# A change to a kernel

A Trainium2 kernel in raw Bass. Each change is traced through the code before it is run; then its result is given, and at the end why.

## The inputs

From the reference program:

~~~python
kernel_name = 'mk_seq_postln_d1_jaxref_r8_99b0c4'
~~~

The reference program's inputs, by name, type and shape:

~~~text
L0_attn_input_embeds: bfloat16 [8, 256, 128]
L0_attn_Wq: bfloat16 [1024, 128]
L0_attn_bq: bfloat16 [1024]
L0_attn_Wk: bfloat16 [1024, 128]
L0_attn_bk: bfloat16 [1024]
L0_attn_Wv: bfloat16 [1024, 128]
L0_attn_bv: bfloat16 [1024]
L0_attn_Wo: bfloat16 [128, 1024]
L0_attn_bo: bfloat16 [128]
L0_ffn_gate_w: float32 [128, 8]
L0_ffn_w1: float32 [8, 128, 64]
L0_ffn_b1: float32 [8, 64]
L0_ffn_w2: float32 [8, 64, 128]
L0_ffn_b2: float32 [8, 128]
~~~

## The kernel

This version passes the check below. Parts that the changes do not touch are left out, as marked.

~~~python
from contextlib import ExitStack
import concourse.bass as bass
import numpy as np
from concourse import mybir
ALU = mybir.AluOpType
ACT = mybir.ActivationFunctionType
BF16 = mybir.dt.bfloat16
F32 = mybir.dt.float32
U32 = mybir.dt.uint32
AX_X = mybir.AxisListType.X
P = 128
S = 256
HID = 128
NH = 16
DH = 64
NB = 8
TOK = NB * S
UH = 8
UNITS = NB * NH // UH
QT = S // P
EXPERTS = 8
EH = 64
NE = EXPERTS * EH // P
TC = 512
TT = TC // P
TILES = TOK // P
ROPE_BASE = 10000.0
EPS = 1e-5
EARLY = 3
M_ROW = 64
ROPE_DMAS = 8
TWO_ONES = 0x3F803F80
def columns(parts):
    at, first = {}, 0
    for name, width in parts:
        at[name] = (first, first + width)
        first += width
    return at, first
PACK_B, COLS_B = columns([("wv", NH * DH), ("wqk1", 2 * 4 * P), ("wqk01", 4 * P), ("cos", S), ("sin", S),
                          ("wqk00", 4 * P), ("bqk", 16), ("xT0", S), ("xT1", TOK - S), ("wo", 8 * HID), ("bv", 8),
                          ("bo", HID), ("ident", P)])
PACK_F, COLS_F = columns([("w1", EXPERTS * EH), ("gate_w", EXPERTS), ("b1", NE), ("w2", NE * HID), ("b2", HID),
                          ("expert_id", EXPERTS)])
def postln_block(nc, packed_b, packed_f, expert_of, out):
    with ExitStack() as ctx:
        def sb(name, shape, dt):
            return ctx.enter_context(nc.sbuf_tensor(name, shape, dt))
        def sem(name):
            return ctx.enter_context(nc.semaphore(name))
        in_b = sb("in_b", [P, COLS_B], BF16)
        in_f = sb("in_f", [P, COLS_F], F32)
        def part_b(name):
            return in_b[:, PACK_B[name][0]:PACK_B[name][1]]
        def part_f(name):
            return in_f[:, PACK_F[name][0]:PACK_F[name][1]]
# ... lines 56 to 76 left out
        roped = sb("roped", [P, 2, 2, 2, 2, S], BF16)
# ... lines 78 to 105 left out
        exp_of = sb("exp_of", [24, NE, P], BF16)
# ... lines 107 to 133 left out
        def bank(name):
            return ctx.enter_context(nc.psum_tensor(name, [P, 512], F32))
        ps_s = [bank(f"ps_s{i}") for i in range(2)]
# ... lines 137 to 144 left out
        in_late = sem("in_late")
# ... lines 146 to 159 left out
        rope_ready = sem("rope_ready")
# ... lines 161 to 164 left out
        s_ready = sem("s_ready")
        max_done = sem("max_done")
# ... lines 167 to 194 left out
        LN_STEPS = 4
        G_STEPS = 16
        X1_TURNS = [(0, 8), (8, 4), (12, 4)]
        X1_BANK = (1, 0, 1)
        ROUTED = [(0, TILES - TT), (TILES - TT, TT)]
        PIECES = [(TT * tc, TT) for tc in range(TOK // TC - 1)] + [(TILES - TT, TT // 2), (TILES - TT // 2, TT // 2)]
        PIECE_BANKS = [ps_o[0], ps_o[1], ps_o[0], ps_o[1], ps_m[1]]
        LAST = NB - 1
        Z_STEPS = 4
        def maxima_at(T, i):
            u, h = (T + 1, EARLY + i) if i < UH - EARLY else (T + 2, i - (UH - EARLY))
            return [(u, h)] if 0 <= u < UNITS else []
        block = ctx.enter_context(nc.Block())
        def need(eng, s, value):
            if isinstance(value, int) and value <= 0:
                return
            eng.wait_ge(s, value)
        def run(eng, slot):
            for T in range(UNITS + 1):
                slot(T, 0)
        def n(it, per_unit, units, more=0):
            return it * (4 * per_unit) + (per_unit * units + more)
        def has(T):
            return dict(attend=0 <= T < UNITS, maxima=0 <= T + 1 < UNITS, value=0 <= T + 2 < UNITS,
                        rotate=0 <= T + 3 < UNITS, project=0 <= T + 4 < UNITS, close=T in range(2, UNITS, 2))
        @block.sync
        def _(sp):
            first, end = PACK_B["wqk00"][0], PACK_B["xT0"][1]
            second = PACK_B["wqk01"][0]
            sp.dma_start(in_b[:, first:end], packed_b[:, first:end]).then_inc(in_first, 16)
            sp.dma_start(in_b[:, 0:second], packed_b[:, 0:second]).then_inc(in_second, 16)
            sp.dma_start(in_b[:, end:COLS_B], packed_b[:, end:COLS_B]).then_inc(in_rest, 16)
            def maxima_row(u):
                sp.wait_ge(mT_ready, u + 1)
                if u == 0:
                    sp.wait_ge(pad_ready, 4)
                    sp.wait_ge(pool_pad, 4)
                sp.dma_start(qk[M_ROW:M_ROW + 1, u % 4, 0], mT_sb[:, u % 2, :]).then_inc(m_in[u % 2], 16)
            def regroup(u):
                sp.wait_ge(rope_ready, 2 * u + 2)
                for g in range(4):
                    for half in range(2):
                        sp.dma_start(qk[32 * half:32 * half + 32, u % 4, :, g],
                                     roped[32 * g:32 * g + 32, u % 2, half]).then_inc(qk_in[u % 4], 16)
            def slot(T, it):
                s = has(T)
                if s["maxima"]:
                    maxima_row(T + 1)
                if s["rotate"]:
                    regroup(T + 3)
            regroup(0)
            maxima_row(0)
            regroup(1)
            regroup(2)
            sp.dma_start(in_f[:], packed_f).then_inc(in_late, 16)
            sp.dma_start(exp_of[:], expert_of).then_inc(in_late, 16)
            run(sp, slot)
            for p, (first, count) in enumerate(PIECES):
                sp.wait_ge(y_out, p + 1)
                sp.dma_start(out[:, first:first + count, :], y_sb[:, p % 2, 0:count]).then_inc(stored[p % 2], 16)
            for i in range(2):
                sp.wait_ge(stored[i], 16 * len(PIECES[i::2]))
        @block.tensor
        def _(pe):
            read_out = [None, None]
            def take(i, reader, value):
                if read_out[i] is not None:
                    pe.wait_ge(*read_out[i])
                read_out[i] = (reader, value)
            pe.wait_ge(in_first, 16)
            def project(u, g, a, it):
                take(1 - a, raw_ready, n(it, 4, u, 2 * g + a + 1))
                if u == 0 and g == 1:
                    pe.wait_ge(in_table, 16)
                tok = (u // 2) * S
                for half in range(2):
                    mm = nc.tensor.matmul(ps_m[1 - a][:, half * S:half * S + S], wqk[u % 2][g][:, a, half, :],
                                          xT_sb[:, tok:tok + S], start=True, stop=True)
                mm.then_inc(proj_ready, 1)
            def value(u, c, it):
                take(c, v_ready, n(it, 2, u, c + 1))
                tok = (u // 2) * S + (u % 2) * P
                nc.tensor.matmul(ps_m[c][:], xT_sb[:, tok:tok + P], wv_sb[:, c * 512:c * 512 + 512],
                                 start=True, stop=True).then_inc(v_proj, 1)
            def maxima(u, h, it):
                if u == 1:
                    pe.wait_ge(rope_ready, 4)
                    need(pe, max_done, UH + h - 1)
                    rows = roped[32 * (h % 4):32 * (h % 4) + 32]
                    for t in range(QT):
                        for half in range(2):
                            mm = nc.tensor.matmul(ps_s[h % 2][:, t * S:t * S + S],
                                                  rows[:, u, half, 0, h // 4, t * P:t * P + P],
                                                  rows[:, u, half, 1, h // 4, :],
                                                  start=(half == 0), stop=(half == 1))
                    mm.then_inc(s_ready, 1)
                    return
                if h == 0:
                    need(pe, qk_in[u % 4], it * (16 * ROPE_DMAS) + 16 * ROPE_DMAS * (u // 4 + 1))
                need(pe, max_done, n(it, UH, u, h - 1))
                for t in range(QT):
                    mm = nc.tensor.matmul(ps_s[h % 2][:, t * S:t * S + S],
                                          qk[0:DH, u % 4, 0, h % 4, h // 4, t * P:t * P + P],
                                          qk[0:DH, u % 4, 1, h % 4, h // 4, :], start=True, stop=True)
                mm.then_inc(s_ready, 1)
            def first_maxima(heads):
                pe.wait_ge(rope_ready, 1 + heads[0] // 4)
                if heads[0] >= 4:
                    pe.wait_ge(max_done, heads[-1] - 3)
                for t in range(QT):
                    for half in range(2):
                        for h in heads:
                            rows = roped[32 * (h % 4):32 * (h % 4) + 32]
                            mm = nc.tensor.matmul(first_banks[h % 4][:, t * S:t * S + S],
                                                  rows[:, 0, half, 0, h // 4, t * P:t * P + P],
                                                  rows[:, 0, half, 1, h // 4, :],
                                                  start=(half == 0), stop=(half == 1))
                            if t == QT - 1 and half == 1:
                                mm.then_inc(s_ready, 1)
            def turn_maxima(u, it):
                take(1, mT_ready, n(it, 1, u, 1))
                pe.wait_ge(max_done, n(it, UH, u, UH))
                nc.tensor.transpose(ps_m[1][0:UH * QT, 0:P // 2].bitcast(BF16),
                                    row_max[:, u % 2].rearrange("p g j t -> p (g j t)"),
                                    id_sb[:]).then_inc(mT_psum, 1)
            def scores(u, h, it):
                if h == 0:
                    need(pe, m_in[u % 2], it * 32 + 16 * (u // 2 + 1))
                if u == 0 and h == 0:
                    pe.wait_ge(max_done, UH)
                need(pe, exp_done, n(it, UH, u, h - 1))
                for c in range(QT):
                    mm = nc.tensor.matmul(ps_t[h % 2][:, c * S:c * S + S],
                                          qk[:, u % 4, 1, h % 4, h // 4, c * P:c * P + P],
                                          qk[:, u % 4, 0, h % 4, h // 4, :], start=True, stop=True)
                mm.then_inc(t_ready, 1)
            def times_v(u, h, it):
                pe.wait_ge(exp_done, n(it, UH, u, h + 1))
                if h == 0:
                    pe.wait_ge(v_ready, n(it, 2, 2 * (u // 2), 4))
                if h % 2 == 0:
                    need(pe, norm_done, n(it, 4, u, h // 2 - 1))
                head = UH * (u % 2) + h
                for t in range(QT):
                    for c in range(QT):
                        col = (DH + 1) * (2 * (h % 2) + t)
                        mm = nc.tensor.matmul(ps_o[(h // 2) % 2][:, col:col + DH + 1],
                                              probs[:, h % 4, c, t * P:t * P + P],
                                              v_sb[:, (u // 2) % 2, c, head, :],
                                              start=(c == 0), stop=(c == QT - 1))
                mm.then_inc(pv_done, 1)
            def turn_o(b, t, it):
                take(t, oT_ready, it * 4 + 2 * b + t + 1)
                pe.wait_ge(norm_done, n(it, 4, 2 * b, 8))
                for c in range(8):
                    mm = nc.tensor.transpose(ps_m[t][:, 64 * c:64 * c + 64].bitcast(BF16),
                                             o_sb[:, b % 2, t, 2 * c:2 * c + 2, :].rearrange("p h d -> p (h d)"),
                                             id_sb[:])
                mm.then_inc(oT_psum, 1)
            def out_proj(b, it):
                take(0, ln_step, LN_STEPS * b + 4)
                pe.wait_ge(oT_ready, 2 * b + 2)
                if b == 0:
                    pe.wait_ge(bias_step, 5)
                for t in range(QT):
                    y = ps_m[0][:, t * HID:t * HID + HID]
                    tok = b * S + t * P
                    nc.tensor.matmul(y, row_share[:], bias_p[:], start=True, stop=False)
                    nc.tensor.matmul(y, xT_sb[:, tok:tok + P], id_sb[:], start=False, stop=False)
                    for c in range(8):
                        mm = nc.tensor.matmul(y, oT_sb[:, t, c, :], wo_sb[:, c, :], start=False, stop=(c == 7))
                mm.then_inc(wo_done, 1)
            def biases():
                pe.wait_ge(bv_ready, 1)
                take(0, bias_read, 1)
                nc.tensor.matmul(ps_m[0][:, 0:HID], ones_row[:], bo_sb[:], start=True, stop=False)
                for c in range(8):
                    mm = nc.tensor.matmul(ps_m[0][:, 0:HID], bv_rep[:, c, :], wo_sb[:, c, :],
                                          start=False, stop=(c == 7))
                mm.then_inc(bias_ready, 1)
            def turn_x1(i):
                first, count = X1_TURNS[i]
                take(X1_BANK[i], x1T_ready, i + 1)
                pe.wait_ge(ln_step, LN_STEPS * ((first + count) // QT))
                for t in range(count):
                    mm = nc.tensor.transpose(ps_m[X1_BANK[i]][:, 64 * t:64 * t + 64].bitcast(BF16),
                                             x1[:, first + t, :], id_sb[:])
                mm.then_inc(x1T_psum, 1)
            def logits(r):
                take(0, g_step, G_STEPS * r + 2)
                pe.wait_ge(x1T_ready, 2 + r)
                pe.wait_ge(split_step, 5)
                first, count = ROUTED[r]
                for t in range(count):
                    for part in range(3):
                        mm = nc.tensor.matmul(ps_m[0][:, t * EXPERTS:(t + 1) * EXPERTS],
                                              x1T[:, (first + t) * P:(first + t) * P + P],
                                              g_p[:, part, :], start=(part == 0), stop=(part == 2))
                mm.then_inc(logits_ready, 1)
            def turn_weights(i):
                bank, first, count = ((0, 0, 8), (1, 8, 4), (0, 12, 4))[i]
                take(bank, wtT_ready, i + 1)
                pe.wait_ge(g_step, G_STEPS * (1 + i // 2))
                for t in range(count):
                    mm = nc.tensor.transpose(ps_m[bank][0:24, 64 * t:64 * t + 64].bitcast(BF16),
                                             wt_p[:, first + t].rearrange("p a e -> p (a e)"), id_sb[:])
                mm.then_inc(wtT_psum, 1)
            def hidden(k):
                tc, c = k // NE, k % NE
                if k == 0:
                    pe.wait_ge(max_done, UNITS * UH)
                    pe.wait_ge(split_step, 10)
                if c == 0 and tc in (0, 2, 3):
                    pe.wait_ge(x1T_ready, max(tc, 1))
                need(pe, gelu_done, k - 1)
                for part in range(3):
                    mm = nc.tensor.matmul(ps_s[k % 2][:], w1_p[:, part, c * P:c * P + P],
                                          x1T[:, tc * TC:tc * TC + TC], start=(part == 0), stop=(part == 2))
                mm.then_inc(h_ready, 1)
            def spread_weights(k):
                tc, c = k // NE, k % NE
                if k == 0:
                    pe.wait_ge(exp_done, UNITS * UH)
                need(pe, hs_ready, k - 1)
                nc.tensor.matmul(ps_t[k % 2][:], exp_of[:, c, :], wtT[:, tc * TC:tc * TC + TC],
                                 start=True, stop=True).then_inc(w_ready, 1)
            def experts_out(tc, t):
# ... lines 422 to 435 left out
                if TT * tc + t + 1 in [first + count for first, count in PIECES]:
                    mm.then_inc(y_ready, 1)
            def slot(T, it):
                s = has(T)
                b = (T - 2) // 2
                def find_scores(i):
                    for u, h in maxima_at(T, i):
                        maxima(u, h, it)
# ... lines 444 to 446 left out
                if T == 13:
                    turn_x1(0)
                if s["project"]:
                    project(T + 4, 0, 0, it)
                if T == 14:
                    logits(0)
                if T >= 1:
                    times_v(T - 1, 6, it)
                find_scores(1)
                if s["attend"]:
                    scores(T, 1, it)
                if s["project"]:
                    project(T + 4, 0, 1, it)
                    project(T + 4, 1, 0, it)
                if T >= 1:
                    times_v(T - 1, 7, it)
                find_scores(2)
                if T == 15:
                    hidden(0)
                if s["attend"]:
                    scores(T, 2, it)
                if s["project"]:
                    project(T + 4, 1, 1, it)
                if s["attend"]:
                    times_v(T, 0, it)
                find_scores(3)
                if s["attend"]:
                    scores(T, 3, it)
                if s["close"]:
                    turn_o(b, 0, it)
# ... lines 477 to 479 left out
                if s["attend"]:
                    times_v(T, 1, it)
                find_scores(4)
                if T == 15:
                    turn_weights(0)
                if s["attend"]:
                    scores(T, 4, it)
                if T == 15:
                    turn_weights(1)
                if s["attend"]:
                    times_v(T, 2, it)
                if s["value"]:
                    value(T + 2, 0, it)
                    value(T + 2, 1, it)
                find_scores(5)
                if s["attend"]:
                    scores(T, 5, it)
                if s["maxima"]:
                    turn_maxima(T + 1, it)
                if T == 15:
                    hidden(1)
                if s["attend"]:
                    times_v(T, 3, it)
                find_scores(6)
                if s["close"]:
                    out_proj(b, it)
                if s["attend"]:
                    scores(T, 6, it)
                if T == 0:
                    biases()
                if s["attend"]:
                    times_v(T, 4, it)
                find_scores(7)
                if s["attend"]:
                    scores(T, 7, it)
                    times_v(T, 5, it)
            for i in range(4):
                project(0, i // 2, i % 2, 0)
            pe.wait_ge(in_second, 16)
            first_maxima([0, 1, 2, 3])
            project(1, 0, 0, 0)
            project(1, 0, 1, 0)
            first_maxima([4, 5])
            project(1, 1, 0, 0)
            first_maxima([6, 7])
            project(1, 1, 1, 0)
            pe.wait_ge(in_rest, 16)
            turn_maxima(0, 0)
            for i in range(4):
                project(2, i // 2, i % 2, 0)
            for c in range(4):
                value(c // 2, c % 2, 0)
            for h in range(EARLY):
                maxima(1, h, 0)
            for i in range(4):
                project(3, i // 2, i % 2, 0)
            run(pe, slot)
            turn_o(LAST, 0, 0)
            turn_o(LAST, 1, 0)
            pe.wait_ge(wtT_ready, 2)
            pe.wait_ge(split_step, 15)
            for k in range(NE * TOK // TC):
                if k >= 2:
                    hidden(k)
                if k == 3 * NE:
# ... lines 545 to 559 left out
        def _(act):
# ... lines 561 to 564 left out
            act.wait_ge(consts_ready, 1)
            def read_proj(u, g, a, it):
                act.wait_ge(proj_ready, n(it, 4, u, 2 * g + a + 1))
                if g == 0 and a == 0 and 2 <= u < 5:
                    act.wait_ge(rope_ready, 2 * (u - 2) + 2)
                if g == 0 and a == 0 and u >= 5:
                    act.wait_ge(products_ready, u - 4)
                for half in range(2):
                    chunk = 4 * (u % 2) + 2 * g + half
                    last = nc.scalar.activation(raw[:, u % 2, g, a, half, :], ps_m[1 - a][:, half * S:half * S + S],
                                                ACT.Identity, bias=bqk[:, a, chunk:chunk + 1])
                last.then_inc(raw_ready, 1)
            def read_value(u, c, it):
                act.wait_ge(v_proj, n(it, 2, u, c + 1))
                nc.scalar.copy(v_sb[:, (u // 2) % 2, u % 2, UH * c:UH * c + UH, 0:DH],
                               ps_m[c][:].rearrange("p (h d) -> p h d", d=DH)).then_inc(v_ready, 1)
            def read_oT(b, t, it):
                act.wait_ge(oT_psum, it * 4 + 2 * b + t + 1)
                nc.scalar.copy(oT_sb[:, t].rearrange("p c s -> p (c s)"), ps_m[t][:].bitcast(BF16)).then_inc(oT_ready, 1)
            def exp(u, h, it):
                act.wait_ge(t_ready, n(it, UH, u, h + 1))
                need(act, pv_done, n(it, UH, u, h - 3))
                nc.scalar.activation(probs[:, h % 4].rearrange("p c s -> p (c s)"), ps_t[h % 2][:], ACT.Exp,
                                     scale=DH ** -0.5).then_inc(exp_done, 1)
            def gate_exp(r):
                act.wait_ge(g_step, G_STEPS * r + 2)
                first, count = ROUTED[r]
                nc.scalar.activation(g_e[:, first:first + count], g_sh[:, first:first + count], ACT.Exp).then_inc(g_exp, 1)
            def repeat_bv():
                act.wait_ge(in_rest, 16)
                nc.scalar.copy(bv_rep[:], bv_sb[:].unsqueeze(2).broadcast_to([P, 8, P])).then_inc(bv_ready, 1)
            def read_bias():
                act.wait_ge(bias_ready, 1)
                nc.scalar.copy(bias[:], ps_m[0][:, 0:HID]).then_inc(bias_read, 1)
            def slot(T, it):
                s = has(T)
                if s["attend"]:
                    exp(T, 0, it)
                if T == 14:
                    gate_exp(0)
                if s["project"]:
                    read_proj(T + 4, 0, 0, it)
                if s["attend"]:
                    exp(T, 1, it)
                if s["project"]:
                    read_proj(T + 4, 0, 1, it)
                    read_proj(T + 4, 1, 0, it)
                    read_proj(T + 4, 1, 1, it)
                if s["attend"]:
                    exp(T, 2, it)
                if s["attend"]:
                    exp(T, 3, it)
                if s["close"]:
                    read_oT((T - 2) // 2, 0, it)
                    read_oT((T - 2) // 2, 1, it)
                if s["attend"]:
                    exp(T, 4, it)
                if s["value"]:
                    read_value(T + 2, 0, it)
                    read_value(T + 2, 1, it)
                if s["attend"]:
                    exp(T, 5, it)
                if s["attend"]:
                    exp(T, 6, it)
                if T == 0:
                    read_bias()
                if s["attend"]:
                    exp(T, 7, it)
            for u in range(3):
                for i in range(4):
                    read_proj(u, i // 2, i % 2, 0)
            for c in range(4):
                read_value(c // 2, c % 2, 0)
            for i in range(4):
                read_proj(3, i // 2, i % 2, 0)
            repeat_bv()
            run(act, slot)
            act.wait_ge(in_late, 2 * 16)
            for k in range(NE * TOK // TC):
                act.wait_ge(h_ready, k + 1)
                need(act, hs_ready, k - 2)
                nc.scalar.activation(hg[:, k % 3, :], ps_s[k % 2][:], ACT.Gelu,
                                     bias=b1_sb[:, k % NE:k % NE + 1]).then_inc(gelu_done, 1)
                if k < 2:
                    read_oT(LAST, k, 0)
                if k == 7:
                    gate_exp(1)
        @block.gpsimd
        def _(pool):
            splits = [0]
            def step(ins):
                splits[0] += 1
                ins.then_inc(split_step, 1)
                pool.wait_ge(split_step, splits[0])
            def split(whole, rest, parts):
                step(nc.gpsimd.tensor_copy(parts(0), whole))
                step(nc.gpsimd.tensor_tensor(rest, whole, parts(0), ALU.subtract))
                step(nc.gpsimd.tensor_copy(parts(1), rest))
                step(nc.gpsimd.tensor_tensor(rest, rest, parts(1), ALU.subtract))
                step(nc.gpsimd.tensor_copy(parts(2), rest))
            def products(u, piece):
                g, by, table = piece // 2, (by_cos, by_sin)[piece % 2], (cos_sb, sin_sb)[piece % 2]
                if piece == 0:
                    pool.wait_ge(rope_ready, 2 * u)
                    pool.wait_ge(raw_ready, 4 * u + 4)
                last = nc.gpsimd.tensor_tensor(by[:, g].rearrange("p a h s -> p (a h) s"),
                                               raw[:, u % 2, g].rearrange("p a h s -> p (a h) s"),
                                               table[:].unsqueeze(1).broadcast_to([P, 4, S]), ALU.mult)
                if piece == 3:
                    last.then_inc(products_ready, 1)
            def inverse_deviation(b):
                pool.wait_ge(ln_step, LN_STEPS * b + 3)
                nc.gpsimd.tensor_tensor(rs1[:], ve1[:], mhalf[:, 0:QT], ALU.pow).then_inc(rs1_ready, 1)
            def split_bias():
                pool.wait_ge(bias_read, 1)
                nc.gpsimd.tensor_copy(bias_p[:], bias[:]).then_inc(bias_step, 1)
                pool.wait_ge(bias_step, 1)
                nc.gpsimd.tensor_tensor(bias_r[64:P], bias[64:P], bias_p[64:P], ALU.subtract).then_inc(bias_step, 1)
                pool.wait_ge(bias_step, 2)
                nc.gpsimd.tensor_copy(bias_p[64:P], bias_r[64:P]).then_inc(bias_step, 1)
                pool.wait_ge(bias_step, 3)
                nc.gpsimd.tensor_tensor(bias_r[96:P], bias_r[96:P], bias_p[96:P], ALU.subtract).then_inc(bias_step, 1)
                pool.wait_ge(bias_step, 4)
                nc.gpsimd.tensor_copy(bias_p[96:P], bias_r[96:P]).then_inc(bias_step, 1)
                pool.wait_ge(bias_step, 5)
            def slot(T, it):
                s = has(T)
                if s["project"]:
                    for piece in range(3):
                        products(T + 4, piece)
                if s["close"]:
                    inverse_deviation((T - 2) // 2)
                if s["project"]:
                    products(T + 4, 3)
                if T == 0:
                    split_bias()
                if T == 13:
                    pool.wait_ge(in_late, 2 * 16)
                    split(g_sb[:], g_r[:], lambda i: g_p[:, i, :])
                    split(w1_sb[:], w1_r[:], lambda i: w1_p[:, i, :])
                    split(b2_sb[:], b2_r[:], lambda i: b2_p[:, i, :])
            for i in range(2, 4):
                q_pad, k_pad = [qk[M_ROW:P, i, a].rearrange("p g j s -> p (g j s)").bitcast(U32) for a in range(2)]
                nc.gpsimd.memset(q_pad, 0).then_inc(pool_pad, 1)
                nc.gpsimd.memset(k_pad, TWO_ONES).then_inc(pool_pad, 1)
            pool.wait_ge(in_table, 16)
            pool.wait_ge(pool_pad, 4)
            for piece in range(4):
                products(3, piece)
            run(pool, slot)
            inverse_deviation(LAST)
            for p, (first, count) in enumerate(PIECES):
                pool.wait_ge(z_step, Z_STEPS * (p + 1))
                nc.gpsimd.tensor_tensor(rs2[:, 0:count], ve2[:, 0:count], mhalf[:, 0:count], ALU.pow).then_inc(rs2_ready, 1)
        @block.vector
        def _(dve):
            nc.vector.memset(half_b[:], 0.5).then_inc(half_ready, 1)
            nc.vector.memset(mhalf[:], -0.5)
            nc.vector.memset(ones_row[:], 1.0)
            nc.vector.memset(row_share[0:64], 1 / 64)
            nc.vector.memset(row_share[64:P], 1 / 32)
            nc.vector.memset(v_sb[:].rearrange("p b c h d -> p (b c h) d")[:, :, DH:DH + 1], 1.0)
            for i in range(2):
                q_pad, k_pad = [qk[M_ROW:P, i, a].rearrange("p g j s -> p (g j s)").bitcast(U32) for a in range(2)]
                nc.vector.memset(q_pad, 0).then_inc(pad_ready, 1)
                nc.vector.memset(k_pad, TWO_ONES).then_inc(pad_ready, 1)
            dve.wait_ge(in_first, 16)
            nc.vector.tensor_copy(bqk[:], part_b("bqk").rearrange("p (a c) -> p a c", a=2)).then_inc(consts_ready, 1)
            dve.wait_ge(in_table, 16)
            def products(u, gs, by, table, done):
                dve.wait_ge(raw_ready, 4 * u + 2 * gs.stop)
                by_rows = by[:, gs].rearrange("p g a h s -> p (g a h) s")
                nc.vector.tensor_tensor(by_rows, raw[:, u % 2, gs].rearrange("p g a h s -> p (g a h) s"),
                                        table[:].unsqueeze(1).broadcast_to([P, 4 * (gs.stop - gs.start), S]),
                                        ALU.mult).then_inc(done, 1)
            def rotate(u, gs, half):
                r = roped[:, u % 2, half, :, gs, :].rearrange("p a g s -> p g a s")
                c, s = by_cos[:, gs, :, half, :], by_sin[:, gs, :, 1 - half, :]
                return nc.vector.tensor_tensor(r, c, s, (ALU.subtract, ALU.add)[half])
            def rope_first(g):
                products(0, slice(g, g + 1), by_cos, cos_sb, cos_ready)
                products(0, slice(g, g + 1), by_sin, sin_sb, sin_ready)
                dve.wait_ge(cos_ready, g + 1)
                dve.wait_ge(sin_ready, g + 1)
                rotate(0, slice(g, g + 1), 0)
                rotate(0, slice(g, g + 1), 1).then_inc(rope_ready, 1)
            def rope(u, k):
                both = slice(0, 2)
                if k == 0:
                    dve.wait_ge(rope_ready, 2 * u)
                    products(u, both, by_cos, cos_sb, cos_ready)
                if k == 1:
                    products(u, both, by_sin, sin_sb, sin_ready)
                if k == 2:
                    if u < 3:
                        dve.wait_ge(cos_ready, u + 2)
                        dve.wait_ge(sin_ready, u + 2)
                    else:
                        dve.wait_ge(products_ready, u - 2)
                    if u >= 2:
                        dve.wait_ge(qk_in[(u - 2) % 4], 16 * ROPE_DMAS * ((u - 2) // 4 + 1))
                    rotate(u, both, 0).then_inc(rope_ready, 1)
                if k == 3:
                    rotate(u, both, 1).then_inc(rope_ready, 1)
            def row_maxima(u, h, it):
                dve.wait_ge(s_ready, n(it, UH, u, h + 1))
                if h == 0:
                    need(dve, mT_psum, n(it, 1, u - 2, 1))
                of_head = first_banks[h % 4] if u == 0 else ps_s[h % 2]
                nc.vector.tensor_reduce(row_max[:, u % 2, h % 4, h // 4, :], of_head[:].rearrange("p (t s) -> p t s", s=S),
                                        AX_X, ALU.max, negate=True).then_inc(max_done, 1)
            def read_mT(u, it):
                dve.wait_ge(mT_psum, n(it, 1, u, 1))
                w = 16 * ((u - 2) // 2 + 1)
                need(dve, m_in[u % 2], it * 32 + w)
                nc.vector.tensor_copy(mT_sb[:, u % 2, :], ps_m[1][0:UH * QT, 0:P // 2].bitcast(BF16)).then_inc(mT_ready, 1)
            def invert_sums(u, pair, it):
                dve.wait_ge(pv_done, n(it, UH, u, 2 * pair + 2))
                o = ps_o[pair % 2][:, 0:4 * (DH + 1)].rearrange("p (k d) -> p k d", d=DH + 1)
                nc.vector.reciprocal(r_sum[:, pair % 2, :], o[:, :, DH]).then_inc(sum_inv, 1)
            def normalise(u, pair, it):
                o = ps_o[pair % 2][:, 0:4 * (DH + 1)].rearrange("p (k d) -> p k d", d=DH + 1)
                dve.wait_ge(sum_inv, n(it, 4, u, pair + 1))
                b = u // 2
                head = UH * (u % 2) + 2 * pair
                nc.vector.tensor_tensor(
                    o_sb[:, b % 2, :, head:head + 2, :].rearrange("p t h d -> p h t d"),
                    o[:, :, 0:DH].rearrange("p (h t) d -> p h t d", t=QT),
                    r_sum[:, pair % 2, :].rearrange("p (h t) -> p h t", t=QT).unsqueeze(3).broadcast_to([P, 2, QT, DH]),
                    ALU.mult).then_inc(norm_done, 1)
# ... lines 795 to 812 left out
            def read_x1T(i):
                first, count = X1_TURNS[i]
                dve.wait_ge(x1T_psum, i + 1)
                nc.vector.tensor_copy(x1T[:, first * P:(first + count) * P],
                                      ps_m[X1_BANK[i]][:, 0:64 * count].bitcast(BF16)).then_inc(x1T_ready, 1)
            def route(r, k):
                first, count = ROUTED[r]
                tiles = slice(first, first + count)
                def over_experts(a):
                    return a.unsqueeze(2).broadcast_to([P, count, EXPERTS])
                if k == 1:
                    dve.wait_ge(logits_ready, r + 1)
                elif k == 3:
                    dve.wait_ge(g_exp, r + 1)
                else:
                    dve.wait_ge(g_step, G_STEPS * r + k - 1)
                lg = ps_m[0][:, 0:count * EXPERTS].rearrange("p (t e) -> p t e", e=EXPERTS)
                if k == 1:
                    last = nc.vector.tensor_reduce(g_mx[:, tiles], lg, AX_X, ALU.max)
                if k == 2:
                    last = nc.vector.tensor_tensor(g_sh[:, tiles], lg, over_experts(g_mx[:, tiles]), ALU.subtract)
                if k == 3:
                    last = nc.vector.tensor_reduce(g_sum[:, tiles], g_e[:, tiles], AX_X, ALU.add)
                if k == 4:
                    last = nc.vector.reciprocal(g_rs[:, tiles], g_sum[:, tiles])
                if k == 5:
                    last = nc.vector.tensor_tensor(gates[:, tiles], g_e[:, tiles], over_experts(g_rs[:, tiles]), ALU.mult)
                if k == 6:
                    for t in range(first, first + count):
                        last = nc.vector.max(out=top_v[:, t, :], in_=gates[:, t, :])
                if k == 7:
                    nc.vector.tensor_tensor(tok_w[:, tiles], top_v[:, tiles, 0], top_v[:, tiles, 1], ALU.add)
                    for t in range(first, first + count):
                        last = nc.vector.max_index(out=top_i[:, t, :], in_max=top_v[:, t, :], in_values=gates[:, t, :])
                if k == 8:
                    last = nc.vector.tensor_copy(top_f[:, tiles, 0:2], top_i[:, tiles, 0:2])
                if k == 9:
                    ids = exp_id[:].unsqueeze(1).broadcast_to([P, count, EXPERTS])
                    if r == 0:
                        dve.wait_ge(in_late, 2 * 16)
                    nc.vector.tensor_tensor(sel0[:, tiles], ids, over_experts(top_f[:, tiles, 0]), ALU.is_equal)
                    last = nc.vector.tensor_tensor(sel1[:, tiles], ids, over_experts(top_f[:, tiles, 1]), ALU.is_equal)
                if k == 10:
                    last = nc.vector.tensor_tensor(sel[:, tiles], sel0[:, tiles], sel1[:, tiles], ALU.add)
                if k == 11:
                    last = nc.vector.tensor_tensor(wt[:, tiles], sel[:, tiles], over_experts(tok_w[:, tiles]), ALU.mult)
                if k == 12:
                    last = nc.vector.tensor_copy(wt_p[:, tiles, 0, :], wt[:, tiles])
                if k == 13:
                    last = nc.vector.tensor_tensor(wt_r[:, tiles], wt[:, tiles], wt_p[:, tiles, 0, :], ALU.subtract)
                if k == 14:
                    last = nc.vector.tensor_copy(wt_p[:, tiles, 1, :], wt_r[:, tiles])
                if k == 15:
                    last = nc.vector.tensor_tensor(wt_r2[:, tiles], wt_r[:, tiles], wt_p[:, tiles, 1, :], ALU.subtract)
                if k == 16:
                    last = nc.vector.tensor_copy(wt_p[:, tiles, 2, :], wt_r2[:, tiles])
                last.then_inc(g_step, 1)
            def read_weights(i):
                bank, first, count = ((0, 0, 8), (1, 8, 4), (0, 12, 4))[i]
                dve.wait_ge(wtT_psum, i + 1)
                nc.vector.tensor_copy(wtT[:, first * P:(first + count) * P],
                                      ps_m[bank][0:24, 0:64 * count].bitcast(BF16)).then_inc(wtT_ready, 1)
            def slot(T, it):
                s = has(T)
                b = (T - 2) // 2
                def find_maxima(i):
                    for u, h in maxima_at(T, i):
                        row_maxima(u, h, it)
                find_maxima(0)
                if T == 15:
                    route(0, 10)
                    route(0, 11)
                if T >= 1:
                    normalise(T - 1, 2, it)
                find_maxima(1)
                if T == 15:
# ... lines 889 to 891 left out
                if T >= 1:
                    invert_sums(T - 1, 3, it)
                if T == 15:
                    route(0, 15)
                if T == 14:
                    route(0, 1)
                    route(0, 2)
                find_maxima(2)
                if T == 15:
                    route(0, 16)
                if T >= 1:
                    normalise(T - 1, 3, it)
                if s["rotate"] and T != 0:
                    rope(T + 3, 2)
                if T == 13:
                    read_x1T(0)
                find_maxima(3)
                if T == 15:
                    read_weights(0)
                if T == 14:
                    route(0, 3)
                if s["rotate"] and T != 0:
                    rope(T + 3, 3)
                if T == 14:
                    route(0, 4)
                if s["attend"]:
                    invert_sums(T, 0, it)
                find_maxima(4)
                if T == 13:
                    read_x1T(1)
                if s["attend"]:
                    normalise(T, 0, it)
                if T == 15:
                    read_weights(1)
                find_maxima(5)
                if T == 14:
                    route(0, 5)
                    route(0, 6)
                if s["maxima"]:
                    read_mT(T + 1, it)
                if s["attend"]:
                    invert_sums(T, 1, it)
                if T == 0:
                    rope(3, 2)
                find_maxima(6)
                if T == 0:
                    rope(3, 3)
                if s["attend"]:
                    normalise(T, 1, it)
                if T == 14:
                    route(0, 7)
                if s["close"]:
                    ln_one(b, 1)
                find_maxima(7)
                if s["close"]:
                    ln_one(b, 2)
# ... lines 948 to 951 left out
                if s["attend"]:
                    invert_sums(T, 2, it)
                if T == 14:
                    route(0, 9)
                if s["close"]:
                    ln_one(b, 4)
            rope_first(0)
            rope_first(1)
            for h in range(UH):
                row_maxima(0, h, 0)
            read_mT(0, 0)
            for k in range(4):
                rope(1, k)
            for h in range(EARLY):
                row_maxima(1, h, 0)
            for k in range(4):
                rope(2, k)
            run(dve, slot)
            def weigh(k):
                tc, c = k // NE, k % NE
                dve.wait_ge(w_ready, k + 1)
                dve.wait_ge(gelu_done, k + 1)
                need(dve, y_ready, tc - 1)
                nc.vector.tensor_tensor(hs[:, tc % 2, c, :], hg[:, k % 3, :], ps_t[k % 2][:],
                                        ALU.mult).then_inc(hs_ready, 1)
            def residual(p):
                first, count = PIECES[p]
                dve.wait_ge(y_ready, p + 1)
                y = PIECE_BANKS[p][:, 0:count * HID].rearrange("p (t d) -> p t d", d=HID)
                nc.vector.tensor_tensor(z[:, p % 2, 0:count], y, x1[:, first:first + count, :], ALU.add).then_inc(z_step, 1)
# ... lines 982 to 993 left out
            def normed(p):
                dve.wait_ge(rs2_ready, p + 1)
                need(dve, stored[p % 2], 16 * (p // 2))
                for t in range(PIECES[p][1]):
                    last = nc.vector.tensor_scalar(y_sb[:, p % 2, t, :], z[:, p % 2, t, :], mv2[:, t, 0:1],
                                                   rs2[:, t:t + 1], ALU.subtract, ALU.mult)
                last.then_inc(y_out, 1)
# ... lines 1001 to 1030 left out
def kernel(L0_attn_input_embeds, L0_attn_Wq, L0_attn_bq, L0_attn_Wk, L0_attn_bk, L0_attn_Wv, L0_attn_bv,
# ... lines 1032 to 1037 left out
    def by_half(w):
        w = np.asarray(w)
        w = w.reshape(4, 4, 2, 32, -1).transpose(4, 0, 2, 1, 3)
        return np.ascontiguousarray(w.reshape(w.shape[0], 8, P))
    inv_freq = (1.0 / ROPE_BASE ** (np.arange(0, DH, 2, dtype=np.float32) / np.float32(DH))).astype(np.float32)
    angle = np.arange(S, dtype=np.float32)[None, :] * np.tile(inv_freq, 4)[:, None]
    row = np.arange(P)
    expert_of = np.zeros((24, NE, P), bf16)
# ... lines 1046 to 1070 left out
    parts_f = {
# ... lines 1072 to 1076 left out
        "expert_id": np.tile(np.arange(EXPERTS, dtype=np.float32), (P, 1)),
# ... lines 1078 to 1084 left out
    args = {k: nc.dram_tensor(f"in_{k}", v.shape, mybir.dt.from_np(v.dtype), kind="ExternalInput").ap()
            for k, v in arrays.items()}
    out = nc.dram_tensor("out", (P, TILES, HID), F32, kind="ExternalOutput").ap()
# ... lines 1088 to 1092 left out
~~~

## The check

Each version is built for the chip and then run in the instruction-level simulator with its race detector on. The run must end, and the outputs must be finite and agree with the reference within bounds. A version can fail by a data race, a semaphore race, a deadlock, NaN or inf, wrong values, a read of memory that it has not written, or a refusal by the build. The simulator fills memory that was never written with NaN and refuses most reads of bytes that still belong to an earlier tile.

## Change 1, to the kernel above

~~~diff
--- before.py
+++ after.py
@@ -210,7 +210,7 @@
                 return
             eng.wait_ge(s, value)
         def run(eng, slot):
-            for T in range(UNITS + 1):
+            for T in range(1, UNITS + 1):
                 slot(T, 0)
         def n(it, per_unit, units, more=0):
             return it * (4 * per_unit) + (per_unit * units + more)
@@ -242,12 +242,14 @@
                     maxima_row(T + 1)
                 if s["rotate"]:
                     regroup(T + 3)
+                if T == 3:
+                    sp.dma_start(in_f[:], packed_f).then_inc(in_late, 16)
+                    sp.dma_start(exp_of[:], expert_of).then_inc(in_late, 16)
             regroup(0)
             maxima_row(0)
             regroup(1)
             regroup(2)
-            sp.dma_start(in_f[:], packed_f).then_inc(in_late, 16)
-            sp.dma_start(exp_of[:], expert_of).then_inc(in_late, 16)
+            slot(0, 0)
             run(sp, slot)
             for p, (first, count) in enumerate(PIECES):
                 sp.wait_ge(y_out, p + 1)
@@ -277,19 +279,7 @@
                 nc.tensor.matmul(ps_m[c][:], xT_sb[:, tok:tok + P], wv_sb[:, c * 512:c * 512 + 512],
                                  start=True, stop=True).then_inc(v_proj, 1)
             def maxima(u, h, it):
-                if u == 1:
-                    pe.wait_ge(rope_ready, 4)
-                    need(pe, max_done, UH + h - 1)
-                    rows = roped[32 * (h % 4):32 * (h % 4) + 32]
-                    for t in range(QT):
-                        for half in range(2):
-                            mm = nc.tensor.matmul(ps_s[h % 2][:, t * S:t * S + S],
-                                                  rows[:, u, half, 0, h // 4, t * P:t * P + P],
-                                                  rows[:, u, half, 1, h // 4, :],
-                                                  start=(half == 0), stop=(half == 1))
-                    mm.then_inc(s_ready, 1)
-                    return
-                if h == 0:
+                if h == 0 or (u, h) == (2, EARLY):
                     need(pe, qk_in[u % 4], it * (16 * ROPE_DMAS) + 16 * ROPE_DMAS * (u // 4 + 1))
                 need(pe, max_done, n(it, UH, u, h - 1))
                 for t in range(QT):
@@ -308,6 +298,19 @@
                             mm = nc.tensor.matmul(first_banks[h % 4][:, t * S:t * S + S],
                                                   rows[:, 0, half, 0, h // 4, t * P:t * P + P],
                                                   rows[:, 0, half, 1, h // 4, :],
+                                                  start=(half == 0), stop=(half == 1))
+                            if t == QT - 1 and half == 1:
+                                mm.then_inc(s_ready, 1)
+            def direct_maxima(u, heads):
+                pe.wait_ge(rope_ready, 2 * u + 2)
+                pe.wait_ge(max_done, UH * u + heads[-1] - 1)
+                for t in range(QT):
+                    for half in range(2):
+                        for h in heads:
+                            rows = roped[32 * (h % 4):32 * (h % 4) + 32]
+                            mm = nc.tensor.matmul(ps_s[h % 2][:, t * S:t * S + S],
+                                                  rows[:, u % 2, half, 0, h // 4, t * P:t * P + P],
+                                                  rows[:, u % 2, half, 1, h // 4, :],
                                                   start=(half == 0), stop=(half == 1))
                             if t == QT - 1 and half == 1:
                                 mm.then_inc(s_ready, 1)
@@ -488,6 +491,9 @@
                     turn_weights(1)
                 if s["attend"]:
                     times_v(T, 2, it)
+                if T == 1:
+                    value(2, 0, it)
+                    value(2, 1, it)
                 if s["value"]:
                     value(T + 2, 0, it)
                     value(T + 2, 1, it)
@@ -505,7 +511,7 @@
                     out_proj(b, it)
                 if s["attend"]:
                     scores(T, 6, it)
-                if T == 0:
+                if T == 1:
                     biases()
                 if s["attend"]:
                     times_v(T, 4, it)
@@ -513,26 +519,57 @@
                 if s["attend"]:
                     scores(T, 7, it)
                     times_v(T, 5, it)
+            def first_slot():
+                scores(0, 0, 0)
+                scores(0, 1, 0)
+                project(3, 0, 0, 0)
+                project(3, 0, 1, 0)
+                direct_maxima(1, [0, 1])
+                scores(0, 2, 0)
+                times_v(0, 0, 0)
+                project(3, 1, 0, 0)
+                project(3, 1, 1, 0)
+                scores(0, 3, 0)
+                times_v(0, 1, 0)
+                direct_maxima(1, [2, 3])
+                scores(0, 4, 0)
+                times_v(0, 2, 0)
+                value(1, 0, 0)
+                value(1, 1, 0)
+                direct_maxima(1, [4, 5])
+                scores(0, 5, 0)
+                times_v(0, 3, 0)
+                project(4, 0, 0, 0)
+                project(4, 0, 1, 0)
+                direct_maxima(1, [6, 7])
+                scores(0, 6, 0)
+                times_v(0, 4, 0)
+                turn_maxima(1, 0)
+                project(4, 1, 0, 0)
+                direct_maxima(2, [0, 1])
+                scores(0, 7, 0)
+                times_v(0, 5, 0)
+                project(4, 1, 1, 0)
+                direct_maxima(2, [2])
             for i in range(4):
                 project(0, i // 2, i % 2, 0)
             pe.wait_ge(in_second, 16)
-            first_maxima([0, 1, 2, 3])
             project(1, 0, 0, 0)
             project(1, 0, 1, 0)
-            first_maxima([4, 5])
+            first_maxima([0, 1, 2, 3])
             project(1, 1, 0, 0)
-            first_maxima([6, 7])
             project(1, 1, 1, 0)
             pe.wait_ge(in_rest, 16)
+            project(2, 0, 0, 0)
+            project(2, 0, 1, 0)
+            first_maxima([4, 5])
+            project(2, 1, 0, 0)
+            first_maxima([6, 7])
+            project(2, 1, 1, 0)
             turn_maxima(0, 0)
-            for i in range(4):
-                project(2, i // 2, i % 2, 0)
-            for c in range(4):
-                value(c // 2, c % 2, 0)
-            for h in range(EARLY):
-                maxima(1, h, 0)
-            for i in range(4):
-                project(3, i // 2, i % 2, 0)
+            value(0, 0, 0)
+            value(0, 1, 0)
+            first_slot()
             run(pe, slot)
             turn_o(LAST, 0, 0)
             turn_o(LAST, 1, 0)
@@ -619,6 +656,9 @@
                     read_oT((T - 2) // 2, 1, it)
                 if s["attend"]:
                     exp(T, 4, it)
+                if T == 1:
+                    read_value(2, 0, it)
+                    read_value(2, 1, it)
                 if s["value"]:
                     read_value(T + 2, 0, it)
                     read_value(T + 2, 1, it)
@@ -626,18 +666,34 @@
                     exp(T, 5, it)
                 if s["attend"]:
                     exp(T, 6, it)
-                if T == 0:
+                if T == 1:
                     read_bias()
                 if s["attend"]:
                     exp(T, 7, it)
             for u in range(3):
                 for i in range(4):
                     read_proj(u, i // 2, i % 2, 0)
-            for c in range(4):
-                read_value(c // 2, c % 2, 0)
-            for i in range(4):
-                read_proj(3, i // 2, i % 2, 0)
+            for c in range(2):
+                read_value(0, c, 0)
             repeat_bv()
+            exp(0, 0, 0)
+            exp(0, 1, 0)
+            read_proj(3, 0, 0, 0)
+            read_proj(3, 0, 1, 0)
+            exp(0, 2, 0)
+            read_proj(3, 1, 0, 0)
+            read_proj(3, 1, 1, 0)
+            exp(0, 3, 0)
+            exp(0, 4, 0)
+            read_value(1, 0, 0)
+            read_value(1, 1, 0)
+            exp(0, 5, 0)
+            read_proj(4, 0, 0, 0)
+            read_proj(4, 0, 1, 0)
+            exp(0, 6, 0)
+            read_proj(4, 1, 0, 0)
+            exp(0, 7, 0)
+            read_proj(4, 1, 1, 0)
             run(act, slot)
             act.wait_ge(in_late, 2 * 16)
             for k in range(NE * TOK // TC):
@@ -696,7 +752,7 @@
                     inverse_deviation((T - 2) // 2)
                 if s["project"]:
                     products(T + 4, 3)
-                if T == 0:
+                if T == 1:
                     split_bias()
                 if T == 13:
                     pool.wait_ge(in_late, 2 * 16)
@@ -711,6 +767,7 @@
             pool.wait_ge(pool_pad, 4)
             for piece in range(4):
                 products(3, piece)
+            slot(0, 0)
             run(pool, slot)
             inverse_deviation(LAST)
             for p, (first, count) in enumerate(PIECES):
@@ -724,12 +781,14 @@
             nc.vector.memset(row_share[0:64], 1 / 64)
             nc.vector.memset(row_share[64:P], 1 / 32)
             nc.vector.memset(v_sb[:].rearrange("p b c h d -> p (b c h) d")[:, :, DH:DH + 1], 1.0)
-            for i in range(2):
+            def pads(i):
                 q_pad, k_pad = [qk[M_ROW:P, i, a].rearrange("p g j s -> p (g j s)").bitcast(U32) for a in range(2)]
                 nc.vector.memset(q_pad, 0).then_inc(pad_ready, 1)
                 nc.vector.memset(k_pad, TWO_ONES).then_inc(pad_ready, 1)
+            pads(0)
             dve.wait_ge(in_first, 16)
             nc.vector.tensor_copy(bqk[:], part_b("bqk").rearrange("p (a c) -> p a c", a=2)).then_inc(consts_ready, 1)
+            pads(1)
             dve.wait_ge(in_table, 16)
             def products(u, gs, by, table, done):
                 dve.wait_ge(raw_ready, 4 * u + 2 * gs.stop)
@@ -901,7 +960,7 @@
                     route(0, 16)
                 if T >= 1:
                     normalise(T - 1, 3, it)
-                if s["rotate"] and T != 0:
+                if s["rotate"]:
                     rope(T + 3, 2)
                 if T == 13:
                     read_x1T(0)
@@ -910,7 +969,7 @@
                     read_weights(0)
                 if T == 14:
                     route(0, 3)
-                if s["rotate"] and T != 0:
+                if s["rotate"]:
                     rope(T + 3, 3)
                 if T == 14:
                     route(0, 4)
@@ -931,11 +990,7 @@
                     read_mT(T + 1, it)
                 if s["attend"]:
                     invert_sums(T, 1, it)
-                if T == 0:
-                    rope(3, 2)
                 find_maxima(6)
-                if T == 0:
-                    rope(3, 3)
                 if s["attend"]:
                     normalise(T, 1, it)
                 if T == 14:
@@ -962,10 +1017,27 @@
             read_mT(0, 0)
             for k in range(4):
                 rope(1, k)
-            for h in range(EARLY):
-                row_maxima(1, h, 0)
             for k in range(4):
                 rope(2, k)
+            row_maxima(1, 0, 0)
+            row_maxima(1, 1, 0)
+            invert_sums(0, 0, 0)
+            row_maxima(1, 2, 0)
+            normalise(0, 0, 0)
+            row_maxima(1, 3, 0)
+            row_maxima(1, 4, 0)
+            invert_sums(0, 1, 0)
+            row_maxima(1, 5, 0)
+            normalise(0, 1, 0)
+            row_maxima(1, 6, 0)
+            row_maxima(1, 7, 0)
+            read_mT(1, 0)
+            row_maxima(2, 0, 0)
+            row_maxima(2, 1, 0)
+            rope(3, 2)
+            rope(3, 3)
+            row_maxima(2, 2, 0)
+            invert_sums(0, 2, 0)
             run(dve, slot)
             def weigh(k):
                 tc, c = k // NE, k % NE
~~~

### Trace

1. The diff, hunk by hunk.
 - `run`: slots start at T=1 on every engine.
 - SP: `slot(0, 0)` is called explicitly; the `in_f` and `exp_of` loads (`in_late`) move to the end of slot T=3.
 - PE `maxima`: the u==1 branch over `roped` goes; a `qk_in` wait is added at (2, EARLY).
 - PE `direct_maxima(u, heads)` is new: `roped`, `ps_s`, `rope_ready`, `max_done`, `s_ready`.
 - PE slot: `value(2, c)` is added at T=1; `biases` moves from T=0 to T=1.
 - PE: `first_slot` is new, and the prologue is reordered (banks `ps_m`, `ps_s`, `ps_t`, `ps_o`).
 - ACT: `read_value(2, c)` and `read_bias` at T=1; the prologue is expanded with exps, `read_proj(3..4)` and `read_value(1, c)`.
 - Pool: `split_bias` at T=1; `slot(0, 0)` called explicitly.
 - DVE: `pads(0)` and `pads(1)` stand around the `bqk` copy; `rope(3, 2..3)` leaves slot 0; a written-out slot 0 follows `rope(2, k)`.

2. SP. The order is regroup(0), maxima_row(0), regroup(1), regroup(2), then slot(0): maxima_row(1) waits `mT_ready` 2, and regroup(3) waits `rope_ready` 8. DVE gives `mT_ready` 2 in `read_mT(1, 0)` and 8 in `rope(3, 3)`, in that order. The late loads leave at T=3. The waits for `in_late` 32 are at Pool T=13, in ACT after `run`, and in `route` k==9. In the printed lines no user of `in_f` comes before such a wait. Both increments are required for 32, so neither alone can satisfy the wait.

3. Pads. `pad_ready` still rises four times, and `maxima_row(0)` waits for 4. `pads(1)` does not wait on anything produced by SP but `in_first`, whose load SP issues first. It writes partitions 64 to 127 of `qk` slot 1, while regroup(1) writes partitions 0 to 63. No overlap.

4. PE prologue. `project(1, 0, *)` comes first, and then `first_maxima([0,1,2,3])` waits `rope_ready` 1, which `rope_first(0)` gives from unit 0 alone. `project(2, 0, 0)` takes `ps_m[1]` after `raw_ready` 7; ACT reads unit 1 without waiting on a rope. ACT's `read_proj(2,0,0)` waits `rope_ready` 2, given by `rope_first(1)`, which depends only on unit 0's raw values. `first_maxima([4, 5])` waits `max_done` 2 and `[6, 7]` waits 4; these cover the earlier heads of those banks. `turn_maxima(0)` takes bank 1 after `raw_ready` 11 and waits `max_done` 8. Nothing stalls here.

5. `value(0, 0)` takes bank 0 after `raw_ready` 12; `value(0, 1)` takes bank 1 after `mT_ready` 1. ACT reads both, so `v_ready` becomes 2. ACT then runs `repeat_bv()` and blocks in `exp(0, 0)` until `t_ready` 1.

6. Does `direct_maxima` overwrite a bank still being read? For unit 1, `[0,1]` waits `max_done` 8+1-1=8, and `[2,3]` waits 10, `[4,5]` 12, `[6,7]` 14. For unit 2, `[0,1]` waits 16 and `[2]` waits 17. Each value covers the previous head in the same bank: head 2 of unit 2 uses `ps_s[0]`, last read for head 0, which is count 17. The two heads of a pair go to different banks from different row tiles, so no bank gets two row tiles at once. The next, `maxima(2, 3)` in slot 1, waits 18 and `qk_in[2]` 128.
 `roped` slot 1 is rewritten by `rope(3, 2)` after `row_maxima(1, 7)`, which waited `s_ready` 16, and after `qk_in[1]` 128. Slot 0 is rewritten by `rope(4, 2)` after `row_maxima(2, 2)`, which waited 19, and after `qk_in[2]` 128. Those reads are closed.

7. Scores of unit 0 read all rows of `qk[:, 0]`, while PE waits only `m_in[0]` 16 and `max_done` 8. The eight regroup(0) DMAs raise `qk_in[0]`, which no printed PE wait in this stretch reads; the Trainium skill's page "DMA: Bandwidth & Descriptors" says completion is not FIFO per issuing engine. The wait and the DMA order here are not altered by the change, though the reads come sooner. This stays open as a possible race on the chip; how the detector treats two DMAs of one queue is not shown.

8. `first_slot`, with PE and ACT side by side.
 - PE: `scores(0,0)`, `scores(0,1)`: `t_ready` 2. ACT: `exp(0,0)`, `exp(0,1)`: `exp_done` 2.
 - PE: `project(3,0,0)` takes bank 1 after `v_ready` 2; `project(3,0,1)` takes bank 0 after `v_ready` 1. Both counts are met.
 - ACT: `read_proj(3,0,0)` waits `rope_ready` 4, from `rope(1, 3)` on DVE. Met.
 - PE: `direct_maxima(1, [0,1])`: met by step 6.
 - PE: `scores(0,2)` needs `exp_done` 1: met. ACT: `exp(0,2)` follows.
 - PE: `times_v(0, 0, 0)`: the first line needs `exp_done` 1, met. The next is `if h == 0: pe.wait_ge(v_ready, n(it, 2, 2 * (u // 2), 4))`.

9. Does that wait ask for more than has been made? With it=0 and u=0, `n(0, 2, 0, 4)` = 2*0 + 4 = 4. `v_ready` is incremented by `read_value` only, once per call. Calls before this point are `read_value(0,0)` and `read_value(0,1)`: the count is 2. Counts 3 and 4 come from ACT's `read_value(1,0)` and `read_value(1,1)`, which wait `v_proj` 3 and 4. Those come from PE's `value(1, 0, 0)` and `value(1, 1, 0)`, which `first_slot` places after `times_v(0, 2, 0)`.
 PE therefore waits at `times_v(0, 0)` for an increment that its own later instructions must enable. The PE stream cannot pass the wait to reach `value(1, 0)`. In the old prologue `for c in range(4): value(c // 2, c % 2, 0)` ran all four before any slot.

10. Could the count of 4 be met some other way? The added `value(2, c)` at T=1 is later still on PE. No hunk edits `times_v` or its wait. The 4 is also a true need: `times_v` reads `v_sb[:, 0, c]` for c=0 and 1, the two token halves, and half 1 is written by `read_value(1, *)`. So the stop is real and does not depend on timing.

11. How the rest stops. ACT passes `exp(0,2)`, then `read_proj(3,1,0)` waits `proj_ready` 15 while PE has given 14. DVE finishes `row_maxima(1,1)`, then `invert_sums(0,0,0)` waits `pv_done` 2, at 0. SP passes regroup(2) and waits `mT_ready` 2; Pool waits `raw_ready` 16 for unit 3. Every engine then waits, directly or through another, on PE.

12. The remaining places, briefly. Slot 1 issues values of units 2 and 3 in order, matching ACT's `read_value(2)` then `read_value(3)`. `biases` and `read_bias` both sit between the T=1 calls on their engines. None of these is reached.

13. Weighing. The certain fault is the circular wait PE `times_v(0,0)` -> `v_ready` 4 -> ACT `read_value(1, *)` -> `v_proj` 3 and 4 -> PE `value(1, *)`, in the first slot of every schedule. The queue-order question of step 7 is only possible, and its wait and DMA order are unchanged. The forecast is a deadlock.

Verdict before the run: it deadlocks (chance of passing: 2 in 100).

### Result

The version deadlocked.

~~~text
DeadlockException: Deadlock detected!
simulate(): machine quiescent with 53 timeline(s) still parked — deadlock:
  core 0 I-2836: parked on SemWait { wait: SyncWait { sync_type: semaphore, id: 114, ant_name: Some("proj_ready"), wait_mode: sem_ge_imm, wait_value: Some(15), wait_reg: None }, receive_overhead_ns: 8 }
  core 0 I-3525: parked on SemWait { wait: SyncWait { sync_type: semaphore, id: 115, ant_name: Some("raw_ready"), wait_mode: sem_ge_imm, wait_value: Some(16), wait_reg: None }, receive_overhead_ns: 35 }
[cut]
~~~

## Trying a fix

Step 9 found this fault and step 11 the two printed parks: `proj_ready` 15 is ACT's `read_proj(3, 1, 0, 0)`, and `raw_ready` 16 is Pool's `products(3, 0)`. The message is cut before PE's own wait, `v_ready` 4. Both `value(1, c, 0)` calls must precede `times_v(0, 0, 0)`.

~~~diff
--- before.py
+++ after.py
@@ -527,4 +527,6 @@
                 direct_maxima(1, [0, 1])
                 scores(0, 2, 0)
+                value(1, 0, 0)
+                value(1, 1, 0)
                 times_v(0, 0, 0)
                 project(3, 1, 0, 0)
@@ -535,6 +537,4 @@
                 scores(0, 4, 0)
                 times_v(0, 2, 0)
-                value(1, 0, 0)
-                value(1, 1, 0)
                 direct_maxima(1, [4, 5])
                 scores(0, 5, 0)
@@ -682,10 +682,10 @@
             read_proj(3, 0, 1, 0)
             exp(0, 2, 0)
+            read_value(1, 0, 0)
+            read_value(1, 1, 0)
             read_proj(3, 1, 0, 0)
             read_proj(3, 1, 1, 0)
             exp(0, 3, 0)
             exp(0, 4, 0)
-            read_value(1, 0, 0)
-            read_value(1, 1, 0)
             exp(0, 5, 0)
             read_proj(4, 0, 0, 0)
~~~

PE's values take banks 0 and 1 after `raw_ready` 14 and 13. ACT reads both after `exp(0, 2, 0)`, giving `v_ready` 4. `project(3, 1, 0, 0)` and `project(3, 1, 1, 0)` then take those banks after counts 4 and 3. Both engines keep one order, and the remaining counts of the first slot close. The risk is a race hidden so far, such as the scores' reads of `qk` behind `m_in` alone, whose waits stay unchanged. Chance of passing: 84 in 100.

The patched version passed the check.

The pass confirms that `v_ready` 4 is now reachable, on the same wait; a chip was not used. It does not settle the scores' reads of `qk` for the chip. The forecast's "behind `m_in` alone" is inexact: `scores(0, 0, 0)` also has `pe.wait_ge(max_done, UH)`, which says nothing of `qk_in[0]`. The patch cures the fault, giving up only the later place of `value(1, *)`.

## Why change 1 failed

A wait cannot be met by increments that depend on instructions behind it in the same stream. This follows from the order of the code. Before the change all four `value` calls ran before any slot, so the count for both token halves was always within reach. A chip would also hang (not run), since the cycle depends on no timing.

The trace in hindsight. The forecast was right. Steps 9 and 10 decided it, and both hold. Step 2 rests partly on left-out lines: the names bound to `in_f` are not printed, nor is the first call of `spread_weights`. Step 7's doubt, `scores(0, 0, 0)` with no PE wait on `qk_in[0]`, stays open for the chip. The starting kernel and the patched version have the same waits here, and their simulator passes do not settle the chip. The deadlock says nothing about the steps on later slots; the patched version's pass only shows that the checker accepts the bank and `roped` waits there.

To carry over. When a prologue is interleaved with the first slot, evaluate each `wait_ge` of the moved calls, and check that no increment it counts depends on work placed after it on its own engine. Here a first-head wait covers both units' `value` calls, not just unit 0's.
